# A change to a kernel

A Trainium2 kernel in raw Bass. Each change is traced through the code before it is run; then its result is given, and at the end why.

## The inputs

From the reference program:

~~~python
kernel_name = 'mk_dlrm_tower_d1_rec_r8_8725f2'
~~~

The reference program's inputs, by name, type and shape:

~~~text
dense_ctx: float32 [1024, 16]
ids: int32 [1024, 32]
tbl_0: float32 [1250, 16]
tbl_1: float32 [1000, 16]
tbl_2: float32 [1000, 16]
tbl_3: float32 [1000, 16]
tbl_4: float32 [125000, 16]
tbl_5: float32 [1250, 16]
tbl_6: float32 [12500, 16]
tbl_7: float32 [1000, 16]
tbl_8: float32 [1000, 16]
tbl_9: float32 [12500, 16]
tbl_10: float32 [1000, 16]
tbl_11: float32 [12500, 16]
tbl_12: float32 [12500, 16]
tbl_13: float32 [12500, 16]
tbl_14: float32 [1000, 16]
tbl_15: float32 [1250, 16]
tbl_16: float32 [1000, 16]
tbl_17: float32 [125000, 16]
tbl_18: float32 [1250, 16]
tbl_19: float32 [1000, 16]
tbl_20: float32 [12500, 16]
tbl_21: float32 [12500, 16]
tbl_22: float32 [12500, 16]
tbl_23: float32 [1250, 16]
tbl_24: float32 [125000, 16]
tbl_25: float32 [1000, 16]
tbl_26: float32 [125000, 16]
tbl_27: float32 [1000, 16]
tbl_28: float32 [12500, 16]
tbl_29: float32 [125000, 16]
tbl_30: float32 [1250, 16]
tbl_31: float32 [1000, 16]
W_top1: float32 [208, 512]
b_top1: float32 [512]
W_top2: float32 [512, 256]
b_top2: float32 [256]
W_top3: float32 [256, 1]
L0_rec_W0: float32 [32, 32, 64]
L0_rec_W1: float32 [32, 64, 64]
L0_rec_W2: float32 [32, 64, 64]
~~~

## The kernel

This version passes the check below.

~~~python
from contextlib import ExitStack
import numpy as np
import concourse.bass as bass
from concourse import mybir
F32 = mybir.dt.float32
I32 = mybir.dt.int32
U32 = mybir.dt.uint32
ALU = mybir.AluOpType
ACT = mybir.ActivationFunctionType
AX_X = mybir.AxisListType.X
P = 128
FIELDS = 32
DIM = 16
BATCH = 1024
MAPS = 64
SAMPLES = 64
COLS = SAMPLES * DIM
HALF = 512
SH = SAMPLES // 2
STREAMS = BATCH // SAMPLES
TB = 2 * SAMPLES
TILES = BATCH // TB
GROUPS = P // FIELDS
GATHERS = SAMPLES // GROUPS
ROWS = 2 * FIELDS
NCH = FIELDS * MAPS // P
BASES = [1, 5, 9, 13, 0, 2, 3, 4, 6, 7, 8, 10, 11, 12, 14, 15]
L0CH = 4
H1, H2 = 512, 256
DENSE = 16
ZD_ROWS = MAPS + DENSE
Y_ROW = 96
ZD_BUFS = 3
ZG_BUFS = 4
DMA_RING = 8192
ORDER = [(0, 0), (0, 1), (1, 0), (0, 2), (1, 1), (1, 2)]
for _t in range(1, TILES):
    ORDER += [(2 * _t + s, layer) for layer in range(3) for s in range(2)]
POOL_CHUNKS = {(0, 0): 0, (1, 0): 0, (0, 1): 4, (1, 1): 2, (0, 2): 4, (1, 2): 2}
POOL_CHUNKS_FIRST = {(0, 0): 0, (1, 0): 0, (0, 1): 0, (1, 1): 4, (0, 2): 0, (1, 2): 4}
GATHERS_BEFORE = 8
GATHERS_AFTER = [1, 1, 1, 1, 4, 4, 1, 1, 1, 1, 4, 4]
GATHERS_FIRST = 64
GATHERS_AFTER_FIRST = [2] * 8
class Plan:
    def __init__(self):
        self.dve, self.pool, self.merged = [], [], []
        nd = ng = 0
        for stream, layer in ORDER:
            n = L0CH if layer == 0 else NCH
            split = n - (POOL_CHUNKS if stream > 1 else POOL_CHUNKS_FIRST)[stream % 2, layer]
            dve = [("dve", nd + i, j, min(2, split - j)) for i, j in enumerate(range(0, split, 2))]
            pool = [("pool", ng + i, j, 1) for i, j in enumerate(range(split, n))]
            merged, taken = [], 0
            for i, item in enumerate(dve):
                merged.append(item)
                while taken < len(pool) and (taken + 1) * len(dve) <= (i + 1) * (len(pool) + 1):
                    merged.append(pool[taken])
                    taken += 1
            self.dve.append(dve)
            self.pool.append(pool)
            self.merged.append(merged + pool[taken:])
            nd += len(dve)
            ng += len(pool)
PLAN = Plan()
def phase_of(stream, layer):
    return ORDER.index((stream, layer))
def before_in_slot(q):
    same = [x for x in range(q) if ORDER[x][0] % 2 == ORDER[q][0] % 2]
    return same[-1] if same else None
def evacuations(q):
    return sum(layer < 2 for _, layer in ORDER[:q + 1])
def build_cin_tower(nc, ids, dense_t, tables, w0a, w0b, w12, wtop1, btop1, wtop2, btop2, wtop3, eye, out):
    with ExitStack() as ctx:
        def sb(name, shape, dt=F32):
            return ctx.enter_context(nc.sbuf_tensor(name, shape, dt))
        def psum(name, shape):
            return ctx.enter_context(nc.psum_tensor(name, shape, F32))
        def sem(name):
            return ctx.enter_context(nc.semaphore(name))
        rolled = sb("rolled", [P, 2, NCH, COLS])
        zd = sb("zd", [P, ZD_BUFS, 2, COLS])
        zg = sb("zg", [P, ZG_BUFS, COLS])
        xk_sb = sb("xk_sb", [P, 2, COLS])
        base = sb("base", [P, COLS])
        relu_ab = sb("relu_ab", [P, 2, HALF])
        emb = sb("emb", [P, 2, GATHERS * DIM])
        ids_sb = sb("ids_sb", [P, 1 + STREAMS * GATHERS], I32)
        index = sb("index", [P, STREAMS * GATHERS], I32)
        w0 = sb("w0", [P, L0CH + 1, MAPS])
        w12_sb = sb("w12_sb", [P, 2, NCH, MAPS])
        wt1a = sb("wt1a", [P, H1])
        wt1b = sb("wt1b", [ZD_ROWS, H1])
        wt2 = sb("wt2", [P, H1 // P, H2])
        wt3 = sb("wt3", [P, H2 // P])
        bt1 = sb("bt1", [P, H1 // P])
        bt2 = sb("bt2", [P, H2 // P])
        eye_sb = sb("eye_sb", [P, P])
        zpart = sb("zpart", [P, 2, 3, 2, SH])
        z01 = sb("z01", [P, TB])
        z2d_y = sb("z2d_y", [P, BATCH])
        h1 = sb("h1", [P, H1 // P, TB])
        h2 = sb("h2", [P, H2 // P, TB])
        z2d, y_sb = z2d_y[0:ZD_ROWS, :], z2d_y[Y_ROW:Y_ROW + 1, :]
        w0rev = zg[:, 0, 0:L0CH * MAPS].rearrange("p (j k) -> p j k", k=MAPS)
        acc = psum("acc", [P, 2, HALF])
        xk_ps = psum("xk_ps", [P, 2, COLS])
        stage = psum("stage", [P, HALF])
        mlp = psum("mlp", [P, HALF])
        scratch = nc.dram_tensor("x0_scratch", [STREAMS, ROWS, COLS], F32, kind="Internal").ap()
        first_ids_in = sem("first_ids_in")
        later_ids_in = sem("later_ids_in")
        first_index = sem("first_index")
        later_index = sem("later_index")
        w0_in = sem("w0_in")
        w0_ready = sem("w0_ready")
        const_in = sem("const_in")
        const_count = 16 * 10
        gathered = [sem("gathered_a"), sem("gathered_b")]
        scratch_in = [sem("scratch_a_in"), sem("scratch_b_in")]
        base_in = sem("base_in")
        rolled_in = [[sem(f"rolled_{'ab'[s]}{j}_in") for j in range(NCH)] for s in range(2)]
        base_ps = sem("base_ps")
        squares_ready = sem("squares_ready")
        zd_ready = sem("zd_ready")
        zd_used = sem("zd_used")
        zg_ready = sem("zg_ready")
        zg_used = sem("zg_used")
        xk_ps_ready = sem("xk_ps_ready")
        xk_sb_ready = sem("xk_sb_ready")
        relu_ready = sem("relu_ready")
        reduced = sem("reduced")
        zsum_done = sem("zsum_done")
        zsum_sb = sem("zsum_sb")
        h1_done = sem("h1_done")
        h1_sb = sem("h1_sb")
        h2_done = sem("h2_done")
        h2_sb = sem("h2_sb")
        y_done = sem("y_done")
        y_ready = sem("y_ready")
        last_z01_done = sem("last_z01_done")
        last_z01_sb = sem("last_z01_sb")
        last_z2_done = sem("last_z2_done")
        last_z2_sb = sem("last_z2_sb")
        last_h1_done = sem("last_h1_done")
        last_h1_sb = sem("last_h1_sb")
        last_h2_done = sem("last_h2_done")
        last_h2_sb = sem("last_h2_sb")
        out_done = sem("out_done")
        block = ctx.enter_context(nc.Block())
        def repeated(x, w):
            return bass.AP(x.tensor, x.offset, [x.ap[0], [0, w], x.ap[-1]])
        def by_half(x):
            return x.rearrange("p (s h b) -> p s h b", s=2, h=2)
        last_h1_bank = [xk_ps[:, 0, 0:TB], xk_ps[:, 0, HALF:HALF + TB], stage[:, 0:TB], acc[:, 0, 0:TB]]
        last_h2_bank = [mlp[:, 0:TB], acc[:, 1, 0:TB]]
        last_y_bank = xk_ps[0:1, 0, 0:TB]
        @block.sync
        def _(sp):
            def store_scratch(i):
                sp.wait_ge(gathered[i % 2], 16 * GATHERS * (i // 2 + 1))
                for copy in range(2):
                    sp.dma_start(scratch[i, copy * FIELDS:(copy + 1) * FIELDS, :].rearrange(
                        "f (g c) -> (f g) c", g=GROUPS), emb[:, i % 2, :]).then_inc(scratch_in[i % 2], 16)
            def rows_from(first, i, step):
                return bass.AP(scratch.tensor, scratch.offset + (i * ROWS + first) * COLS,
                               [[COLS, FIELDS], [step * COLS, GROUPS], [1, COLS]])
            def load_stream(i):
                s = i % 2
                sp.wait_ge(scratch_in[s], 32 * (i // 2 + 1))
                if i > 0:
                    sp.wait_ge(base_ps, 2 * i)
                    sp.wait_ge(squares_ready, i)
                sp.dma_start(base[:, :], rows_from(0, i, 0)).then_inc(base_in, 16)
                order = PLAN.merged[phase_of(i - 2, 2) if i > 1 else phase_of(i, 1)]
                for who, n, first, w in order:
                    if i > 1:
                        sp.wait_ge(zd_ready if who == "dve" else zg_ready, n + 1)
                    for j in range(first, first + w):
                        sp.dma_start(rolled[:, s, j, :], rows_from(BASES[j], i, 1)).then_inc(rolled_in[s][j], 16)
            sp.dma_start(ids_sb[:, 0:1 + GATHERS], ids[:, 0:1 + GATHERS]).then_inc(first_ids_in, 16)
            sp.dma_start(ids_sb[:, 1 + GATHERS:], ids[:, 1 + GATHERS:]).then_inc(later_ids_in, 16)
            sp.dma_start(w0[:, :, :], w0a).then_inc(w0_in, 16)
            sp.dma_start(w0rev, w0b).then_inc(w0_in, 16)
            sp.dma_start(w12_sb[:, 0, :, :], w12[0]).then_inc(const_in, 16)
            sp.dma_start(w12_sb[:, 1, :, :], w12[1]).then_inc(const_in, 16)
            sp.dma_start(eye_sb[:, :], eye).then_inc(const_in, 16)
            sp.dma_start(wt1a[:, :], wtop1[0:P, :]).then_inc(const_in, 16)
            sp.dma_start(wt1b[:, :], wtop1[P:P + ZD_ROWS, :]).then_inc(const_in, 16)
            sp.dma_start(wt2[:, :, :], wtop2.rearrange("(c p) n -> p c n", p=P)).then_inc(const_in, 16)
            sp.dma_start(wt3[:, :], wtop3).then_inc(const_in, 16)
            sp.dma_start(bt1[:, :], btop1).then_inc(const_in, 16)
            sp.dma_start(bt2[:, :], btop2).then_inc(const_in, 16)
            sp.dma_start(z2d[MAPS:ZD_ROWS, :], dense_t).then_inc(const_in, 16)
            store_scratch(0)
            load_stream(0)
            store_scratch(1)
            load_stream(1)
            for t in range(1, TILES):
                store_scratch(2 * t)
                store_scratch(2 * t + 1)
                load_stream(2 * t)
                load_stream(2 * t + 1)
            sp.wait_ge(y_ready, TILES)
            sp.dma_start(out.rearrange("b o -> o b"), y_sb[:, :]).then_inc(out_done, 16)
            sp.wait_ge(out_done, 16)
        @block.gpsimd
        def _(pool):
            def gather(g):
                i, c = g // GATHERS, g % GATHERS
                if c == 0:
                    if i == 1:
                        pool.wait_ge(later_index, 1)
                    if i > 1:
                        pool.wait_ge(scratch_in[i % 2], 32 * (i // 2))
                pool.indirect_dma_start(emb[:, i % 2, c * DIM:(c + 1) * DIM], None, tables,
                                        bass.IndirectOffsetOnAxis(index[:, g:g + 1].bitcast(U32), 0)
                                        ).then_inc(gathered[i % 2], 16)
            def product(q, n, j):
                stream, layer = ORDER[q]
                s = stream % 2
                if n >= ZG_BUFS:
                    pool.wait_ge(zg_used, n - ZG_BUFS + 1)
                if layer == 1:
                    pool.wait_ge(rolled_in[s][j], 16 * (stream // 2 + 1))
                nc.gpsimd.tensor_tensor(zg[:, n % ZG_BUFS, :], rolled[:, s, j, :], xk_sb[:, s, :],
                                        ALU.mult).then_inc(zg_ready, 1)
            total = STREAMS * GATHERS
            pool.wait_ge(first_index, 1)
            done = 0
            for t in range(TILES):
                for g in range(done, min(total, done + (GATHERS_BEFORE if t else GATHERS_FIRST))):
                    gather(g)
                    done = g + 1
                after = iter(GATHERS_AFTER if t else GATHERS_AFTER_FIRST)
                for q in range(6 * t, 6 * t + 6):
                    if PLAN.pool[q]:
                        pool.wait_ge(xk_sb_ready, 4 * evacuations(before_in_slot(q)))
                    for _, n, j, _ in PLAN.pool[q]:
                        product(q, n, j)
                        for g in range(done, min(total, done + next(after))):
                            gather(g)
                            done = g + 1
        @block.vector
        def _(dve):
            dve.wait_ge(first_ids_in, 16)
            nc.vector.tensor_tensor(index[:, 0:GATHERS], ids_sb[:, 1:1 + GATHERS],
                                    ids_sb[:, 0:1].to_broadcast([P, GATHERS]), ALU.add).then_inc(first_index, 1)
            dve.wait_ge(later_ids_in, 16)
            nc.vector.tensor_tensor(index[:, GATHERS:], ids_sb[:, 1 + GATHERS:],
                                    ids_sb[:, 0:1].to_broadcast([P, (STREAMS - 1) * GATHERS]),
                                    ALU.add).then_inc(later_index, 1)
            dve.wait_ge(w0_in, 32)
            nc.vector.tensor_tensor(w0[:, 0:L0CH, :], w0[:, 0:L0CH, :], w0rev,
                                    ALU.add).then_inc(w0_ready, 1)
            def reduce_d(q):
                stream, layer = ORDER[q]
                s, t = stream % 2, stream // 2
                if layer == 0 and s == 0 and t > 1:
                    dve.wait_ge(zsum_done, t - 1)
                dve.wait_ge(relu_ready, q + 1)
                nc.vector.tensor_reduce(zpart[:, t % 2, layer, s, :],
                                        relu_ab[:, s, :].rearrange("p (b d) -> p b d", d=DIM),
                                        AX_X, ALU.add).then_inc(reduced, 1)
            sums_first = {(1, 3): 0, (3, 1): 1, (3, 4): 2, (4, 4): 3, (5, 4): 4}
            sums_after = {(1, 1): -1, (2, 2): 0, (2, 5): 1, (3, 4): 2, (4, 4): 3, (5, 4): 4}
            for t in range(TILES):
                for k in range(6):
                    q = 6 * t + k
                    stream, layer = ORDER[q]
                    s = stream % 2
                    if layer == 0:
                        dve.wait_ge(base_ps, 2 * (stream + 1))
                    else:
                        dve.wait_ge(xk_ps_ready, 4 * evacuations(before_in_slot(q)))
                    for x, (_, n, j, w) in enumerate(PLAN.dve[q]):
                        if n >= ZD_BUFS:
                            dve.wait_ge(zd_used, n - ZD_BUFS + 1)
                        for c in range(j, j + w):
                            if layer == 0 or (layer == 1 and c >= L0CH):
                                dve.wait_ge(rolled_in[s][c], 16 * (stream // 2 + 1))
                        nc.vector.tensor_tensor(zd[:, n % ZD_BUFS, 0:w, :], rolled[:, s, j:j + w, :],
                                                repeated(xk_ps[:, s, :], w), ALU.mult).then_inc(zd_ready, 1)
                        which = (sums_first if t == 0 else sums_after).get((k, x))
                        if which is not None:
                            reduce_d(6 * t + which)
            reduce_d(6 * TILES - 1)
        @block.scalar
        def _(act):
            def base_to_ps(i):
                s = i % 2
                act.wait_ge(base_in, 16 * (i + 1))
                for h in range(2):
                    nc.scalar.copy(xk_ps[:, s, h * HALF:(h + 1) * HALF],
                                   base[:, h * HALF:(h + 1) * HALF]).then_inc(base_ps, 1)
                nc.scalar.activation(xk_sb[:, s, :], base[:, :], ACT.Square).then_inc(squares_ready, 1)
            def evacuate(q):
                stream, layer = ORDER[q]
                s = stream % 2
                who, n, _, _ = PLAN.merged[q][-1]
                act.wait_ge(zd_used if who == "dve" else zg_used, n + 1)
                if layer < 2:
                    for dst, ready in ((xk_ps, xk_ps_ready), (xk_sb, xk_sb_ready)):
                        for h in range(2):
                            for copy in range(2):
                                nc.scalar.activation(
                                    dst[copy * MAPS:(copy + 1) * MAPS, s, h * HALF:(h + 1) * HALF],
                                    acc[h * MAPS:(h + 1) * MAPS, s, :], ACT.Relu).then_inc(ready, 1)
                before = before_in_slot(q)
                if before is not None:
                    act.wait_ge(reduced, before + 1)
                nc.scalar.activation(relu_ab[:, s, :], acc[:, s, :], ACT.Relu).then_inc(relu_ready, 1)
            def zsum_to_sb(m):
                act.wait_ge(zsum_done, m + 1)
                nc.scalar.copy(z01[:, :], mlp[:, 0:TB]).then_inc(zsum_sb, 1)
                nc.scalar.copy(z2d[0:MAPS, m * TB:(m + 1) * TB], mlp[0:MAPS, TB:2 * TB]).then_inc(zsum_sb, 1)
            def h1_to_sb(m):
                act.wait_ge(h1_done, m + 1)
                for c in range(H1 // P):
                    nc.scalar.activation(h1[:, c, :], mlp[:, c * TB:(c + 1) * TB], ACT.Relu,
                                         bias=bt1[:, c:c + 1]).then_inc(h1_sb, 1)
            def h2_to_sb(m):
                act.wait_ge(h2_done, m + 1)
                for c in range(H2 // P):
                    nc.scalar.activation(h2[:, c, :], mlp[:, c * TB:(c + 1) * TB], ACT.Relu,
                                         bias=bt2[:, c:c + 1]).then_inc(h2_sb, 1)
            def y_to_sb(m):
                act.wait_ge(y_done, m + 1)
                nc.scalar.copy(y_sb[:, m * TB:(m + 1) * TB], mlp[0:1, 0:TB]).then_inc(y_ready, 1)
            base_to_ps(0)
            evacuate(0)
            base_to_ps(1)
            evacuate(1)
            evacuate(2)
            evacuate(3)
            base_to_ps(2)
            evacuate(4)
            evacuate(5)
            base_to_ps(3)
            act.wait_ge(const_in, const_count)
            for t in range(1, TILES):
                last = t == TILES - 1
                q = 6 * t
                evacuate(q)
                evacuate(q + 1)
                zsum_to_sb(t - 1)
                evacuate(q + 2)
                h1_to_sb(t - 1)
                evacuate(q + 3)
                h2_to_sb(t - 1)
                evacuate(q + 4)
                if not last:
                    base_to_ps(2 * t + 2)
                y_to_sb(t - 1)
                if last:
                    act.wait_ge(last_z01_done, 1)
                    nc.scalar.copy(z01[:, :], stage[:, 0:TB]).then_inc(last_z01_sb, 1)
                evacuate(q + 5)
                if not last:
                    base_to_ps(2 * t + 3)
            m = TILES - 1
            act.wait_ge(last_z2_done, 1)
            nc.scalar.copy(z2d[0:MAPS, m * TB:], mlp[0:MAPS, TB:2 * TB]).then_inc(last_z2_sb, 1)
            for c in range(H1 // P):
                act.wait_ge(last_h1_done, c + 1)
                nc.scalar.activation(h1[:, c, :], last_h1_bank[c], ACT.Relu, bias=bt1[:, c:c + 1]
                                     ).then_inc(last_h1_sb, 1)
            for c in range(H2 // P):
                act.wait_ge(last_h2_done, c + 1)
                nc.scalar.activation(h2[:, c, :], last_h2_bank[c], ACT.Relu, bias=bt2[:, c:c + 1]
                                     ).then_inc(last_h2_sb, 1)
            act.wait_ge(y_done, TILES)
            nc.scalar.copy(y_sb[:, m * TB:], last_y_bank).then_inc(y_ready, 1)
        @block.tensor
        def _(pe):
            def phase(q):
                stream, layer = ORDER[q]
                s = stream % 2
                merged = PLAN.merged[q]
                before = before_in_slot(q)
                if before is not None:
                    pe.wait_ge(relu_ready, before + 1)
                for i, (who, n, j, w) in enumerate(merged):
                    pe.wait_ge(zd_ready if who == "dve" else zg_ready, n + 1)
                    for c in range(w):
                        weights = w0[:, j + c, :] if layer == 0 else w12_sb[:, layer - 1, j + c, :]
                        z = zd[:, n % ZD_BUFS, c, :] if who == "dve" else zg[:, n % ZG_BUFS, :]
                        for h in range(2):
                            end = nc.tensor.matmul(acc[h * MAPS:(h + 1) * MAPS, s, :], weights,
                                                   z[:, h * HALF:(h + 1) * HALF],
                                                   start=(i == 0 and c == 0),
                                                   stop=(i == len(merged) - 1 and c == w - 1))
                    end.then_inc(zd_used if who == "dve" else zg_used, 1)
                    if layer == 0 and i == 0:
                        pe.wait_ge(squares_ready, stream + 1)
                        for h in range(2):
                            nc.tensor.matmul(acc[h * MAPS:(h + 1) * MAPS, s, :], w0[:, L0CH, :],
                                             xk_sb[:, s, h * HALF:(h + 1) * HALF], start=False, stop=False)
            def half_sums(m, dst, layer):
                for h in range(2):
                    end = nc.tensor.matmul(by_half(dst)[:, :, h, :], eye_sb[:, h * MAPS:(h + 1) * MAPS],
                                           zpart[:, m % 2, layer, :, :], start=True, stop=True)
                return end
            def zsum(m):
                pe.wait_ge(reduced, 6 * (m + 1))
                if m > 0:
                    pe.wait_ge(y_ready, m)
                half_sums(m, mlp[0:MAPS, 0:TB], 0)
                half_sums(m, mlp[MAPS:P, 0:TB], 1)
                half_sums(m, mlp[0:MAPS, TB:2 * TB], 2).then_inc(zsum_done, 1)
            def mlp1(m):
                pe.wait_ge(zsum_sb, 2 * (m + 1))
                for c in range(H1 // P):
                    dst = mlp[:, c * TB:(c + 1) * TB]
                    nc.tensor.matmul(dst, wt1a[:, c * P:(c + 1) * P], z01[:, :], start=True, stop=False)
                    end = nc.tensor.matmul(dst, wt1b[:, c * P:(c + 1) * P], z2d[:, m * TB:(m + 1) * TB],
                                           start=False, stop=True)
                end.then_inc(h1_done, 1)
            def mlp2(m):
                pe.wait_ge(h1_sb, 4 * (m + 1))
                for c in range(H2 // P):
                    for k in range(H1 // P):
                        end = nc.tensor.matmul(mlp[:, c * TB:(c + 1) * TB], wt2[:, k, c * P:(c + 1) * P],
                                               h1[:, k, :], start=(k == 0), stop=(k == H1 // P - 1))
                end.then_inc(h2_done, 1)
            def mlp3(m):
                pe.wait_ge(h2_sb, 2 * (m + 1))
                for k in range(H2 // P):
                    end = nc.tensor.matmul(mlp[0:1, 0:TB], wt3[:, k:k + 1], h2[:, k, :],
                                           start=(k == 0), stop=(k == H2 // P - 1))
                end.then_inc(y_done, 1)
            pe.wait_ge(w0_ready, 1)
            pe.wait_ge(const_in, const_count)
            for q in range(6):
                phase(q)
            for t in range(1, TILES):
                q = 6 * t
                phase(q)
                phase(q + 1)
                zsum(t - 1)
                phase(q + 2)
                mlp1(t - 1)
                phase(q + 3)
                mlp2(t - 1)
                phase(q + 4)
                mlp3(t - 1)
                if t == TILES - 1:
                    pe.wait_ge(reduced, q + 4)
                    half_sums(t, stage[0:MAPS, 0:TB], 0)
                    half_sums(t, stage[MAPS:P, 0:TB], 1).then_inc(last_z01_done, 1)
                phase(q + 5)
            m = TILES - 1
            pe.wait_ge(last_z01_sb, 1)
            pe.wait_ge(relu_ready, 6 * m + 5)
            for c in range(H1 // P):
                nc.tensor.matmul(last_h1_bank[c], wt1a[:, c * P:(c + 1) * P], z01[:, :], start=True, stop=False)
            pe.wait_ge(y_ready, m)
            pe.wait_ge(reduced, 6 * TILES)
            half_sums(m, mlp[0:MAPS, TB:2 * TB], 2).then_inc(last_z2_done, 1)
            pe.wait_ge(last_z2_sb, 1)
            for c in range(H1 // P):
                nc.tensor.matmul(last_h1_bank[c], wt1b[:, c * P:(c + 1) * P], z2d[:, m * TB:],
                                 start=False, stop=True).then_inc(last_h1_done, 1)
            for k in range(H1 // P):
                pe.wait_ge(last_h1_sb, k + 1)
                for c in range(H2 // P):
                    end = nc.tensor.matmul(last_h2_bank[c], wt2[:, k, c * P:(c + 1) * P], h1[:, k, :],
                                           start=(k == 0), stop=(k == H1 // P - 1))
                    if k == H1 // P - 1:
                        end.then_inc(last_h2_done, 1)
            for k in range(H2 // P):
                pe.wait_ge(last_h2_sb, k + 1)
                end = nc.tensor.matmul(last_y_bank, wt3[:, k:k + 1], h2[:, k, :],
                                       start=(k == 0), stop=(k == H2 // P - 1))
            end.then_inc(y_done, 1)
def layout(inputs):
    p = np.arange(P)
    base = np.array(BASES)
    m = (base[:, None] + p[None, :] % 4 + p[None, :] // 4) % FIELDS
    h = np.broadcast_to(p % MAPS, m.shape)
    w12 = np.stack([np.asarray(inputs[f"L0_rec_W{n}"])[m, h].transpose(1, 0, 2) for n in (1, 2)])
    W0 = np.asarray(inputs["L0_rec_W0"])
    h0 = np.broadcast_to(p // 4, m.shape)
    w0a = np.zeros((P, L0CH + 1, MAPS), np.float32)
    w0a[:, 0:L0CH] = W0[m, h0].transpose(1, 0, 2)[:, 0:L0CH]
    w0a[0:P:4, L0CH] = W0[np.arange(FIELDS), np.arange(FIELDS)]
    w0b = np.array(W0[h0, m].transpose(1, 0, 2)[:, 0:L0CH])
    w0b[3:P:4, L0CH - 1] = 0.0
    tables = [np.asarray(inputs[f"tbl_{f}"]) for f in range(FIELDS)]
    first = np.concatenate([[0], np.cumsum([len(x) for x in tables])[:-1]]).astype(np.int32)
    ids = np.asarray(inputs["ids"]).reshape(STREAMS, GROUPS, GATHERS, FIELDS).transpose(3, 1, 0, 2)
    ids = np.concatenate([np.repeat(first, GROUPS)[:, None], ids.reshape(P, STREAMS * GATHERS)], axis=1)
    return {
        "ids": ids.astype(np.int32),
        "dense_t": np.asarray(inputs["dense_ctx"]).T,
        "tables": np.concatenate(tables),
        "w0a": w0a, "w0b": w0b, "w12": w12,
        "wtop1": np.asarray(inputs["W_top1"]), "btop1": np.asarray(inputs["b_top1"]).reshape(-1, P).T,
        "wtop2": np.asarray(inputs["W_top2"]), "btop2": np.asarray(inputs["b_top2"]).reshape(-1, P).T,
        "wtop3": np.asarray(inputs["W_top3"]).reshape(-1, P).T,
        "eye": np.eye(P, dtype=np.float32),
    }
def kernel(**inputs):
    from concourse import bacc
    from concourse.bass_utils import run_bass_kernel_spmd
    arrays = {f"{k}_in": np.ascontiguousarray(v) for k, v in layout(inputs).items()}
    nc = bacc.Bacc("TRN2", target_bir_lowering=False, num_devices=1,
                   dynamic_dma_scratch_size=DMA_RING)
    aps = {k[:-3]: nc.dram_tensor(k, v.shape, mybir.dt.from_np(v.dtype), kind="ExternalInput").ap()
           for k, v in arrays.items()}
    out = nc.dram_tensor("y_out", (BATCH, 1), F32, kind="ExternalOutput").ap()
    build_cin_tower(nc, out=out, **aps)
    r = run_bass_kernel_spmd(nc, [arrays], core_ids=[0])
    return r.results[0]["y_out"]
~~~

## The check

Each version is built for the chip and then run in the instruction-level simulator with its race detector on. The run must end, and the outputs must be finite and agree with the reference within bounds. A version can fail by a data race, a semaphore race, a deadlock, NaN or inf, wrong values, a read of memory that it has not written, or a refusal by the build. The simulator fills memory that was never written with NaN and refuses most reads of bytes that still belong to an earlier tile. The race detector takes semaphore waits and drains, with what follows from them, as order. Queue order serves between TensorE's matmuls and transposes, except in the row-tile case below; on another engine it does not order a compute instruction's write after an earlier compute instruction's read, whatever the distance. It also counts as data races, when nothing orders them, two engines on one PSUM bank and 32-partition quadrant, reads included; two matmuls from different row tiles of one tiling mode into one bank and quadrant; and two Pool instructions in which different Q7 cores both read or both write the same 16 partitions, the cores being counted from each operand's start partition. A wait on an engine's compute instruction covers its earlier compute instructions. Most reads of SBUF or PSUM bytes last written under another tensor's name are refused, padding included.

## Change 1, to the kernel above

~~~diff
--- before.py
+++ after.py
@@ -33,15 +33,17 @@
 ZD_BUFS = 3
 ZG_BUFS = 4
 DMA_RING = 8192
-ORDER = [(0, 0), (0, 1), (1, 0), (0, 2), (1, 1), (1, 2)]
+ORDER = [(0, 0), (0, 1), (1, 0), (0, 2), (1, 1)]
 for _t in range(1, TILES):
-    ORDER += [(2 * _t + s, layer) for layer in range(3) for s in range(2)]
+    ORDER += [(2 * _t, 0), (2 * _t - 1, 2), (2 * _t, 1), (2 * _t + 1, 0), (2 * _t, 2), (2 * _t + 1, 1)]
+ORDER += [(STREAMS - 1, 2)]
+HEAD = 5
 POOL_CHUNKS = {(0, 0): 0, (1, 0): 0, (0, 1): 4, (1, 1): 2, (0, 2): 4, (1, 2): 2}
-POOL_CHUNKS_FIRST = {(0, 0): 0, (1, 0): 0, (0, 1): 0, (1, 1): 4, (0, 2): 0, (1, 2): 4}
-GATHERS_BEFORE = 8
-GATHERS_AFTER = [1, 1, 1, 1, 4, 4, 1, 1, 1, 1, 4, 4]
-GATHERS_FIRST = 64
-GATHERS_AFTER_FIRST = [2] * 8
+POOL_CHUNKS_FIRST = {(0, 0): 0, (1, 0): 0, (0, 1): 0, (1, 1): 2, (0, 2): 0, (1, 2): 2}
+SUMS_AFTER = [5, 5, 4]
+GATHERS_FIRST = 51
+GATHERS_BEFORE = 5
+GATHERS_AFTER = {1: [4, 5], 2: [1, 1, 1, 5], 4: [3, 1, 1, 1], 5: [2, 2]}
 class Plan:
     def __init__(self):
         self.dve, self.pool, self.merged = [], [], []
@@ -68,6 +70,13 @@
 def before_in_slot(q):
     same = [x for x in range(q) if ORDER[x][0] % 2 == ORDER[q][0] % 2]
     return same[-1] if same else None
+def sums_at():
+    items = [(q, x) for q in range(len(ORDER)) for x in range(len(PLAN.dve[q]))]
+    at = []
+    for q, (_, layer) in enumerate(ORDER):
+        i = items.index((q, len(PLAN.dve[q]) - 1)) + SUMS_AFTER[layer]
+        at.append(items[i] if i < len(items) else None)
+    return at
 def evacuations(q):
     return sum(layer < 2 for _, layer in ORDER[:q + 1])
 def build_cin_tower(nc, ids, dense_t, tables, w0a, w0b, w12, wtop1, btop1, wtop2, btop2, wtop3, eye, out):
@@ -192,15 +201,9 @@
             sp.dma_start(bt1[:, :], btop1).then_inc(const_in, 16)
             sp.dma_start(bt2[:, :], btop2).then_inc(const_in, 16)
             sp.dma_start(z2d[MAPS:ZD_ROWS, :], dense_t).then_inc(const_in, 16)
-            store_scratch(0)
-            load_stream(0)
-            store_scratch(1)
-            load_stream(1)
-            for t in range(1, TILES):
-                store_scratch(2 * t)
-                store_scratch(2 * t + 1)
-                load_stream(2 * t)
-                load_stream(2 * t + 1)
+            for i in range(STREAMS):
+                store_scratch(i)
+                load_stream(i)
             sp.wait_ge(y_ready, TILES)
             sp.dma_start(out.rearrange("b o -> o b"), y_sb[:, :]).then_inc(out_done, 16)
             sp.wait_ge(out_done, 16)
@@ -228,19 +231,22 @@
             total = STREAMS * GATHERS
             pool.wait_ge(first_index, 1)
             done = 0
-            for t in range(TILES):
-                for g in range(done, min(total, done + (GATHERS_BEFORE if t else GATHERS_FIRST))):
+            def gathers(n):
+                nonlocal done
+                for g in range(done, min(total, done + n)):
                     gather(g)
                     done = g + 1
-                after = iter(GATHERS_AFTER if t else GATHERS_AFTER_FIRST)
-                for q in range(6 * t, 6 * t + 6):
-                    if PLAN.pool[q]:
-                        pool.wait_ge(xk_sb_ready, 4 * evacuations(before_in_slot(q)))
-                    for _, n, j, _ in PLAN.pool[q]:
-                        product(q, n, j)
-                        for g in range(done, min(total, done + next(after))):
-                            gather(g)
-                            done = g + 1
+            gathers(GATHERS_FIRST)
+            for q in range(len(ORDER)):
+                k = (q - HEAD) % 6
+                if q >= HEAD and k == 0:
+                    gathers(GATHERS_BEFORE)
+                if PLAN.pool[q]:
+                    pool.wait_ge(xk_sb_ready, 4 * evacuations(before_in_slot(q)))
+                for x, (_, n, j, _) in enumerate(PLAN.pool[q]):
+                    product(q, n, j)
+                    if k in GATHERS_AFTER:
+                        gathers(GATHERS_AFTER[k][x])
         @block.vector
         def _(dve):
             dve.wait_ge(first_ids_in, 16)
@@ -262,29 +268,27 @@
                 nc.vector.tensor_reduce(zpart[:, t % 2, layer, s, :],
                                         relu_ab[:, s, :].rearrange("p (b d) -> p b d", d=DIM),
                                         AX_X, ALU.add).then_inc(reduced, 1)
-            sums_first = {(1, 3): 0, (3, 1): 1, (3, 4): 2, (4, 4): 3, (5, 4): 4}
-            sums_after = {(1, 1): -1, (2, 2): 0, (2, 5): 1, (3, 4): 2, (4, 4): 3, (5, 4): 4}
-            for t in range(TILES):
-                for k in range(6):
-                    q = 6 * t + k
-                    stream, layer = ORDER[q]
-                    s = stream % 2
-                    if layer == 0:
-                        dve.wait_ge(base_ps, 2 * (stream + 1))
-                    else:
-                        dve.wait_ge(xk_ps_ready, 4 * evacuations(before_in_slot(q)))
-                    for x, (_, n, j, w) in enumerate(PLAN.dve[q]):
-                        if n >= ZD_BUFS:
-                            dve.wait_ge(zd_used, n - ZD_BUFS + 1)
-                        for c in range(j, j + w):
-                            if layer == 0 or (layer == 1 and c >= L0CH):
-                                dve.wait_ge(rolled_in[s][c], 16 * (stream // 2 + 1))
-                        nc.vector.tensor_tensor(zd[:, n % ZD_BUFS, 0:w, :], rolled[:, s, j:j + w, :],
-                                                repeated(xk_ps[:, s, :], w), ALU.mult).then_inc(zd_ready, 1)
-                        which = (sums_first if t == 0 else sums_after).get((k, x))
-                        if which is not None:
-                            reduce_d(6 * t + which)
-            reduce_d(6 * TILES - 1)
+            sums = sums_at()
+            for q, (stream, layer) in enumerate(ORDER):
+                s = stream % 2
+                if layer == 0:
+                    dve.wait_ge(base_ps, 2 * (stream + 1))
+                else:
+                    dve.wait_ge(xk_ps_ready, 4 * evacuations(before_in_slot(q)))
+                for x, (_, n, j, w) in enumerate(PLAN.dve[q]):
+                    if n >= ZD_BUFS:
+                        dve.wait_ge(zd_used, n - ZD_BUFS + 1)
+                    for c in range(j, j + w):
+                        if layer == 0 or (layer == 1 and c >= L0CH):
+                            dve.wait_ge(rolled_in[s][c], 16 * (stream // 2 + 1))
+                    nc.vector.tensor_tensor(zd[:, n % ZD_BUFS, 0:w, :], rolled[:, s, j:j + w, :],
+                                            repeated(xk_ps[:, s, :], w), ALU.mult).then_inc(zd_ready, 1)
+                    for r in range(q):
+                        if sums[r] == (q, x):
+                            reduce_d(r)
+            for r in range(len(ORDER)):
+                if sums[r] is None:
+                    reduce_d(r)
         @block.scalar
         def _(act):
             def base_to_ps(i):
@@ -330,34 +334,26 @@
             base_to_ps(0)
             evacuate(0)
             base_to_ps(1)
-            evacuate(1)
-            evacuate(2)
-            evacuate(3)
-            base_to_ps(2)
-            evacuate(4)
-            evacuate(5)
-            base_to_ps(3)
-            act.wait_ge(const_in, const_count)
-            for t in range(1, TILES):
-                last = t == TILES - 1
-                q = 6 * t
+            for q in range(1, len(ORDER)):
+                stream, layer = ORDER[q]
+                k = (q - HEAD) % 6 if q >= HEAD else None
+                m = (q - HEAD) // 6
+                if q == HEAD:
+                    act.wait_ge(const_in, const_count)
+                if q < len(ORDER) - 1:
+                    if k == 2:
+                        zsum_to_sb(m)
+                    if k == 4:
+                        h1_to_sb(m)
+                    if k == 5:
+                        h2_to_sb(m)
                 evacuate(q)
-                evacuate(q + 1)
-                zsum_to_sb(t - 1)
-                evacuate(q + 2)
-                h1_to_sb(t - 1)
-                evacuate(q + 3)
-                h2_to_sb(t - 1)
-                evacuate(q + 4)
-                if not last:
-                    base_to_ps(2 * t + 2)
-                y_to_sb(t - 1)
-                if last:
-                    act.wait_ge(last_z01_done, 1)
-                    nc.scalar.copy(z01[:, :], stage[:, 0:TB]).then_inc(last_z01_sb, 1)
-                evacuate(q + 5)
-                if not last:
-                    base_to_ps(2 * t + 3)
+                if k == 5:
+                    y_to_sb(m)
+                if layer == 2 and stream + 2 < STREAMS:
+                    base_to_ps(stream + 2)
+            act.wait_ge(last_z01_done, 1)
+            nc.scalar.copy(z01[:, :], stage[:, 0:TB]).then_inc(last_z01_sb, 1)
             m = TILES - 1
             act.wait_ge(last_z2_done, 1)
             nc.scalar.copy(z2d[0:MAPS, m * TB:], mlp[0:MAPS, TB:2 * TB]).then_inc(last_z2_sb, 1)
@@ -373,7 +369,7 @@
             nc.scalar.copy(y_sb[:, m * TB:], last_y_bank).then_inc(y_ready, 1)
         @block.tensor
         def _(pe):
-            def phase(q):
+            def phase(q, between=None):
                 stream, layer = ORDER[q]
                 s = stream % 2
                 merged = PLAN.merged[q]
@@ -396,13 +392,15 @@
                         for h in range(2):
                             nc.tensor.matmul(acc[h * MAPS:(h + 1) * MAPS, s, :], w0[:, L0CH, :],
                                              xk_sb[:, s, h * HALF:(h + 1) * HALF], start=False, stop=False)
+                    if between is not None and i == len(merged) * 2 // 3:
+                        between()
             def half_sums(m, dst, layer):
                 for h in range(2):
                     end = nc.tensor.matmul(by_half(dst)[:, :, h, :], eye_sb[:, h * MAPS:(h + 1) * MAPS],
                                            zpart[:, m % 2, layer, :, :], start=True, stop=True)
                 return end
             def zsum(m):
-                pe.wait_ge(reduced, 6 * (m + 1))
+                pe.wait_ge(reduced, phase_of(2 * m + 1, 2) + 1)
                 if m > 0:
                     pe.wait_ge(y_ready, m)
                 half_sums(m, mlp[0:MAPS, 0:TB], 0)
@@ -431,31 +429,29 @@
                 end.then_inc(y_done, 1)
             pe.wait_ge(w0_ready, 1)
             pe.wait_ge(const_in, const_count)
-            for q in range(6):
+            def last_sums():
+                pe.wait_ge(reduced, phase_of(STREAMS - 1, 1) + 1)
+                half_sums(TILES - 1, stage[0:MAPS, 0:TB], 0)
+                half_sums(TILES - 1, stage[MAPS:P, 0:TB], 1).then_inc(last_z01_done, 1)
+            for q in range(HEAD):
                 phase(q)
-            for t in range(1, TILES):
-                q = 6 * t
+            for m in range(TILES - 1):
+                q = HEAD + 6 * m
                 phase(q)
                 phase(q + 1)
-                zsum(t - 1)
-                phase(q + 2)
-                mlp1(t - 1)
+                phase(q + 2, lambda: zsum(m))
                 phase(q + 3)
-                mlp2(t - 1)
-                phase(q + 4)
-                mlp3(t - 1)
-                if t == TILES - 1:
-                    pe.wait_ge(reduced, q + 4)
-                    half_sums(t, stage[0:MAPS, 0:TB], 0)
-                    half_sums(t, stage[MAPS:P, 0:TB], 1).then_inc(last_z01_done, 1)
-                phase(q + 5)
+                phase(q + 4, lambda: mlp1(m))
+                phase(q + 5, lambda: mlp2(m))
+                mlp3(m)
+            phase(len(ORDER) - 1, last_sums)
             m = TILES - 1
             pe.wait_ge(last_z01_sb, 1)
-            pe.wait_ge(relu_ready, 6 * m + 5)
+            pe.wait_ge(relu_ready, len(ORDER) - 1)
             for c in range(H1 // P):
                 nc.tensor.matmul(last_h1_bank[c], wt1a[:, c * P:(c + 1) * P], z01[:, :], start=True, stop=False)
             pe.wait_ge(y_ready, m)
-            pe.wait_ge(reduced, 6 * TILES)
+            pe.wait_ge(reduced, len(ORDER))
             half_sums(m, mlp[0:MAPS, TB:2 * TB], 2).then_inc(last_z2_done, 1)
             pe.wait_ge(last_z2_sb, 1)
             for c in range(H1 // P):
~~~

### Trace

1. Hunks in diff order.
- `ORDER` becomes a rotated schedule of 5+42+1 = 48 phases, `HEAD = 5`.
- `POOL_CHUNKS_FIRST` gives (1,1) and (1,2) two Pool chunks each. The gather counts are rewritten.
- `sums_at` places the reductions (`zpart`, `reduced`).
- SP interleaves `store_scratch(i)` with `load_stream(i)` (`emb`, `scratch`, `base`, `rolled`).
- Pool uses `gathers(n)`. DVE has one loop over q.
- ACT has one loop, with `zsum_to_sb`, `h1_to_sb` and `h2_to_sb` before `evacuate`, `y_to_sb` after it, and the `z01` stage copy after the loop.
- PE adds `between` calls inside phases, new `reduced` thresholds and `last_sums`.

2. Phases: q0 (0,0), q1 (0,1), q2 (1,0), q3 (0,2), q4 (1,1), q5 (2,0), q6 (1,2), q7 (2,1), q8 (3,0), q9 (2,2), q10 (3,1), q11 (4,0), q12 (3,2), ..., q45 (14,2), q46 (15,1), q47 (15,2). Each stream keeps its layers in order, and within a slot stream i ends before i+2 begins. DVE items per phase are 2, 8, 2, 8, 7, 2, 7, 6, 2, 6, 7, then 2, 7, 6, 2, 6, 7 repeating. Global item ranges: q1 2-9, q3 12-19, q4 20-26, q6 29-35, q7 36-41, q9 44-49, q10 50-56, q12 59-65.

3. Are the reductions emitted in index order, as the `reduced` counts assume? Targets are r0 item 6, r1 14, r2 16, r3 23, r4 31, r5 33, r6 39, r7 46, r8 48, r9 53, r10 61. An offset drop of 1 is offset by at least one new item, so they never decrease, and ties run in r order. r46 falls on (47, x=4); only r47 is None. `for r in range(q)` includes every target, since each lies in a later phase.

4. Can DVE and ACT block each other through `relu_ab`? `evacuate(q)` waits for `reduced` at before+1. evacuate(3) needs r1 (in q3), evacuate(5) needs r3 (in q4), evacuate(6) needs r4 (q6 x2), evacuate(9) needs r7 (q9 x2), evacuate(12) needs r10 (q12 x2). Each of these reductions waits only for an evacuation already earlier on ACT. At the end, before(47) = 46: evacuate(47) needs r46 inside q47, which needs evacuate(46). No cycle appears.

5. Does `zsum(0)` inside phase 7 stop PE for ever? Merged q7 is d0 d1 p0 d2 p1 d3 p2 d4 p3 d5, and 10*2//3 = 6, the slot of p2. The wait is `reduced` >= 7, r6 after d3. DVE has produced d3 already; r6 waits for evacuate(6), which precedes `zsum_to_sb(0)` on ACT. It completes.

6. `mlp1(0)` is in phase 9 at i=6. ACT has run evacuate(8), then waits in `h1_to_sb(0)`. DVE in q9 needs r7 and r8, relu_ready 8 and 9, both earlier. `mlp2(0)` in phase 10 (9 items, i=6) needs h1_sb 4, given before evacuate(9); DVE's r9 at q10 x3 needs evacuate(9), also before `h2_to_sb(0)`. `mlp3(0)` follows phase 10; `y_to_sb(0)` follows evacuate(10). For m=1, `zsum` in phase 13 needs y_ready 1, already made.

7. Last trip, m=6: q41..q46, with `y_to_sb(6)` at k=5, q=46. `last_sums` in phase 47 runs at i=6; merged is d0 d1 d2 p0 d3 d4 p1 d5 d6, so i=6 is p1. It needs `reduced` >= 47, r46 after d4, needing evacuate(46). PE phase 47 itself waits for relu_ready 47, the same event. ACT's evacuate(47) precedes its `last_z01_done` wait, and PE reaches that increment in mid-phase. This holds.

8. Does a late gather starve `base_to_ps`? The first 51 gathers cover 0-50; stream 3's c=0 waits for `store_scratch(1)`, which follows `load_stream(0)`, with no Pool product in its way. q4 (k=5) adds 2+2 = 55; q5 adds 5 = 60; q6 adds 4 = 64 after its first product, then 5 = 69. Stream 3 is complete for `base_to_ps(3)` after evacuate(6). q7 reaches 77, q9 reaches 80 after its first product, so stream 4 is complete for `base_to_ps(4)` after evacuate(9). q10 gives 87, q11 92, q12 96 then 101. The period adds 32.

9. Gather waits against SP: gather 96 (stream 6) waits for `store_scratch(4)`, after `load_stream(3)`, which needs q6 products. Gather 112 (q15) waits for `store_scratch(5)`, after `load_stream(4)`, needing q9 products. Both lie in the past of Pool. List lengths 2, 4, 4, 2 match the Pool items; for q<5 only q4 has Pool items. q47 has k=0, not a key.

10. Is `rolled` overwritten early, or can its semaphore be met by another load? `load_stream(i)` waits for the (i-2,2) product of each chunk. Layers 1 and 2 have equal Pool splits in both tables, so that product's engine also made the layer-1 read; layer 0 is DVE on chunks 0-3. The product's wait covers earlier reads. Pool's first stream-2 products wait for `rolled_in` 32. `scratch_in` is waited for before the next store of that parity.

11. `xk_ps` and `xk_sb`: `base_to_ps(i)` follows evacuate of (i-2,2), which waits for PE's last merged item, hence after all products. Slots are separate bank pairs, so DVE on one and ACT on the other do not share a bank. `base` is reloaded only after `base_ps` 2i and `squares_ready` i.

12. `zpart`: r11 (4,0) waits for zsum_done 1, set in phase 7; r41 (14,0) waits for 6, from zsum(5) in phase 37. Streams (2m+2) and (2m+3) write the other half, so running ahead of zsum(m) is harmless.

13. `mlp` ownership alternates through zsum_sb, h1_sb, h2_sb, y_ready. `between` writes `mlp` or `stage`, never `acc`, so open accumulation bits in `acc` survive; the Trainium skill's PSUM page confines the first-matmul clear to one bank. `z01` is rewritten after `h1_done`; the final copy is after `y_to_sb(6)`.

14. Tail: PE waits for last_z01_sb, after evacuate(47), so `acc` slots and `xk_ps` slot 0 (last read in q45) are free. y_ready 7 and reduced 48 match the totals. ACT's const wait at q=5 precedes its bias uses. `w0rev` in `zg` slot 0 is read before `w0_ready`, ahead of Pool's first product through evacuate(2). `done` is declared nonlocal; the lambdas run at once with the current m.

15. No fault was found. The riskiest access is zsum's read of `zpart` in mid-phase, closed by `pe.wait_ge(reduced, phase_of(2 * m + 1, 2) + 1)` with in-order reductions. The residual risk is a missed cycle among ACT, Pool gathers and SP. The forecast is a pass.

Verdict before the run: it passes the check (chance of passing: 89 in 100).

### Result

The version passed the check. It also gave the right result on a Trainium2 chip.

## Why change 1 passed

A near version deadlocked:

~~~text
DeadlockException: Deadlock detected!
simulate(): machine quiescent with 25 timeline(s) still parked — deadlock:
  core 0 I-178: parked on SemWait { wait: SyncWait { sync_type: semaphore, id: 108, ant_name: Some("gathered_b"), wait_mode: sem_ge_imm, wait_value: Some(768), wait_reg: None }, receive_overhead_ns: 0 }
  core 0 I-1811: parked on SemWait { wait: SyncWait { sync_type: semaphore, id: 144, ant_name: Some("base_ps"), wait_mode: sem_ge_imm, wait_value: Some(10), wait_reg: None }, receive_overhead_ns: 11 }
[cut]
~~~

From that version to this one:

~~~diff
--- before.py
+++ after.py
@@ -40,9 +40,9 @@
 HEAD = 5
 POOL_CHUNKS = {(0, 0): 0, (1, 0): 0, (0, 1): 4, (1, 1): 2, (0, 2): 4, (1, 2): 2}
-POOL_CHUNKS_FIRST = {(0, 0): 0, (1, 0): 0, (0, 1): 0, (1, 1): 4, (0, 2): 0, (1, 2): 4}
+POOL_CHUNKS_FIRST = {(0, 0): 0, (1, 0): 0, (0, 1): 0, (1, 1): 2, (0, 2): 0, (1, 2): 2}
 SUMS_AFTER = [5, 5, 4]
-GATHERS_FIRST = 2 * 2 * GATHERS
+GATHERS_FIRST = 51
 GATHERS_BEFORE = 5
-GATHERS_AFTER = {1: [4, 4], 2: [0, 0, 2, 6], 4: [1, 1, 1, 1], 5: [3, 4]}
+GATHERS_AFTER = {1: [4, 5], 2: [1, 1, 1, 5], 4: [3, 1, 1, 1], 5: [2, 2]}
 class Plan:
     def __init__(self):
@@ -202,17 +202,7 @@
             sp.dma_start(bt2[:, :], btop2).then_inc(const_in, 16)
             sp.dma_start(z2d[MAPS:ZD_ROWS, :], dense_t).then_inc(const_in, 16)
-            store_scratch(0)
-            load_stream(0)
-            store_scratch(1)
-            load_stream(1)
-            store_scratch(2)
-            load_stream(2)
-            store_scratch(3)
-            load_stream(3)
-            for t in range(2, TILES):
-                store_scratch(2 * t)
-                store_scratch(2 * t + 1)
-                load_stream(2 * t)
-                load_stream(2 * t + 1)
+            for i in range(STREAMS):
+                store_scratch(i)
+                load_stream(i)
             sp.wait_ge(y_ready, TILES)
             sp.dma_start(out.rearrange("b o -> o b"), y_sb[:, :]).then_inc(out_done, 16)
@@ -250,6 +240,5 @@
             for q in range(len(ORDER)):
                 k = (q - HEAD) % 6
-                more = q >= HEAD + 2
-                if more and k == 0:
+                if q >= HEAD and k == 0:
                     gathers(GATHERS_BEFORE)
                 if PLAN.pool[q]:
@@ -257,5 +246,5 @@
                 for x, (_, n, j, _) in enumerate(PLAN.pool[q]):
                     product(q, n, j)
-                    if more and k in GATHERS_AFTER:
+                    if k in GATHERS_AFTER:
                         gathers(GATHERS_AFTER[k][x])
         @block.vector
~~~

The easiest break was the wait cycle from SP through ACT to Pool.

**Near version.** SP ran `store_scratch(4)`, `store_scratch(5)`, then `load_stream(4)`. The message shows `gathered_b` waiting for 768 = 16·16·3, the wait of `store_scratch(5)`, which needs 96 gathers. It also shows `base_ps` waiting for 10, likely DVE at phase 11, (4,0).

By the code, ACT stops in `base_to_ps(4)` before `evacuate(10)`. Pool at phase 12 needs the `xk_sb_ready` increments of that evacuation. By then Pool had issued at most 64+8+4+7+5 = 88 gathers, so the cycle closes.

**This version.** `for i in range(STREAMS):` puts `load_stream(4)` before `store_scratch(5)`, so ACT needs only stream 4's 80 gathers. The counts give 51, 55, 60, 69, 77, and 80 after the first product of phase 9. Those products need nothing from `base_to_ps(4)`. The new counts under the paired SP order would reach only 92 (not run).

**Original kernel.** It also paired the stores. There, gathers reached 96 after the first (3,1) product, and `base_to_ps(4)` came only after evacuating (2,2).

The rule is that a wait holds up everything behind it on its queue. It follows from the code and the message; the Trainium skill's page on DMA puts a DMA's semaphore wait on the issuing sequencer.

The trace in hindsight. The forecast was right. Step 8 decided it: its count reaches 80 after phase 9's first product, before ACT needs stream 4. Step 9 adds that `store_scratch(5)` stands after `load_stream(4)`. Recounted and matching: item ranges and reduction targets in steps 2 and 3, merged orders in 5 and 7, gather totals in 8, and the thresholds in 12 and 14. Step 15 ranked the `zpart` read as the riskiest access, while the near version failed in the cycle it left as "residual risk". The pass settles that doubt. No step rested on left-out lines.

To carry over. When phases are reordered in a kernel whose SP queue waits on gathers that Pool issues between its products, count the gathers Pool can issue before each blocked ACT or DVE wait, and compare with every store wait standing ahead of the load they need.
